# A change to a kernel

A Trainium2 kernel in raw Bass. Each change is traced through the code before it is run; then its result is given, and at the end why.

## The inputs

From the reference program:

~~~python
kernel_name = 'mk_conv_seq_d4_conv_nchw256_r4_8ed606'
~~~

The reference program's inputs, by name, type and shape:

~~~text
x: float32 [16, 64, 16, 16]
L0_conv_wq: float32 [64, 64]
L0_conv_bq: float32 [64]
L0_conv_wk: float32 [64, 64]
L0_conv_bk: float32 [64]
L0_conv_wv: float32 [64, 64]
L0_conv_bv: float32 [64]
L1_conv_w_off: float32 [27, 64, 3, 3]
L1_conv_b_off: float32 [27]
L1_conv_w_dcn: float32 [64, 64, 3, 3]
L1_conv_b_dcn: float32 [64]
L1_conv_gamma: float32 [64]
L1_conv_beta: float32 [64]
L1_conv_running_mean: float32 [64]
L1_conv_running_var: float32 [64]
L2_conv_wq: float32 [64, 64]
L2_conv_bq: float32 [64]
L2_conv_wk: float32 [64, 64]
L2_conv_bk: float32 [64]
L2_conv_wv: float32 [64, 64]
L2_conv_bv: float32 [64]
L2_conv_wp: float32 [64, 64]
L2_conv_bp: float32 [64]
L3_conv_ln1_w: float32 [64]
L3_conv_ln1_b: float32 [64]
L3_conv_dw_w: float32 [3, 3, 1, 64]
L3_conv_dw_b: float32 [64]
L3_conv_lr_dw_w: float32 [5, 1, 64]
L3_conv_lr_dw_b: float32 [64]
L3_conv_lr_g_w: float32 [64, 64]
L3_conv_lr_g_b: float32 [64]
L3_conv_rl_dw_w: float32 [5, 1, 64]
L3_conv_rl_dw_b: float32 [64]
L3_conv_rl_g_w: float32 [64, 64]
L3_conv_rl_g_b: float32 [64]
L3_conv_tb_dw_w: float32 [5, 1, 64]
L3_conv_tb_dw_b: float32 [64]
L3_conv_tb_g_w: float32 [64, 64]
L3_conv_tb_g_b: float32 [64]
L3_conv_bt_dw_w: float32 [5, 1, 64]
L3_conv_bt_dw_b: float32 [64]
L3_conv_bt_g_w: float32 [64, 64]
L3_conv_bt_g_b: float32 [64]
L3_conv_fuse_w: float32 [64, 64]
L3_conv_fuse_b: float32 [64]
L3_conv_ln2_w: float32 [64]
L3_conv_ln2_b: float32 [64]
L3_conv_ff1_w: float32 [256, 64]
L3_conv_ff1_b: float32 [256]
L3_conv_ff2_w: float32 [64, 128]
L3_conv_ff2_b: float32 [64]
~~~

## The kernel

This version passes the check below. Parts that the changes do not touch are left out, as marked.

~~~python
from contextlib import ExitStack
import numpy as np
import concourse.bass as bass
from concourse import mybir
F32 = mybir.dt.float32
F16 = mybir.dt.float16
ALU = mybir.AluOpType
ACT = mybir.ActivationFunctionType
AX_X = mybir.AxisListType.X
IMAGES, C, H, W = 16, 64, 16, 16
PIX = H * W
PAIRS = IMAGES // 2
P = 128
HALVES = PIX // P
HALF_ROWS = H // HALVES
TAPS = 9
AXES = 2 * TAPS
OM = 32
GROUPS = 5
SLOT = 2 * H
SCANS, KS = 4, 5
HID = 2 * C
PW = W + 2
SW = W + 4
UNIT = float(2 ** 12)
BN_EPS, LN_EPS = 1e-5, 1e-6
QK_SCALE = float(C) ** -0.5
PARTS = [
    ("ident", P), ("qk_w", 2 * P), ("qk_b", 2 * P), ("av_w", P + 1), ("off_w", TAPS * 2 * OM), ("off_b", 1),
    ("base", 4 * AXES), ("iota", H), ("dcn_w", TAPS * P), ("bn", 5), ("q_w", P), ("k_w", P), ("v_w", P),
    ("p_w", P), ("v_b", 1), ("q_b", 1), ("k_b", 1), ("p_b", 1), ("ln1", 2), ("dw_w", TAPS), ("dw_b", 1),
    ("scan_w", SCANS * KS), ("scan_b", SCANS), ("gate_w", SCANS * P), ("gate_b", SCANS), ("fuse_w", P),
    ("fuse_b", 1), ("ln2", 2), ("ff1_w", 2 * HID), ("ff1_b", 2), ("ff2_w", C), ("ff2_b", 1),
]
AT, PACK = {}, 0
for _name, _n in PARTS:
    AT[_name] = (PACK, PACK + _n)
    PACK += _n
FIRST = AT["av_w"][0]
EARLY = AT["dcn_w"][0]
SLOTS = 2 * TAPS
PLAN_A = {0: ["qk"], 1: ["attn"], 2: ["attn_norm"], 3: ["attn_t"], 4: ["mix"], 5: ["x1"], 7: ["off"],
          8: ["off_t"], 9: ["hat"], 11: ["abs"], 12: ["hat_y"], 13: ["split"], 15: ["tr0"], 16: ["tr1"],
          17: ["tr2"]}
PLAN_B = {1: ["qk2"], 2: ["v2"], 3: ["logit0"], 4: ["soft0"], 5: ["logit1", "nrm0"], 6: ["soft1"],
          7: ["et0", "nrm1"], 8: ["et1"], 10: ["av", "x3"], 11: ["ln1"], 12: ["dw"], 15: ["gate0"],
          16: ["gate1"]}
PLAN_C = {0: ["scan3", "scan0"], 1: ["scan1"], 2: ["scan2"], 3: ["gated"], 4: ["scan_end"], 6: ["fuse"],
          7: ["ln2"], 9: ["ff0"], 10: ["u0"], 12: ["ff1"], 13: ["u1"], 14: ["ff2"]}
def program(nc, x, par, sel, out):
    ctx = ExitStack()
    with ctx:
        def sb(name, shape, dt=F32):
            return ctx.enter_context(nc.sbuf_tensor("sb_" + name, shape, dt))
        def bank(name):
            return ctx.enter_context(nc.psum_tensor("ps_" + name, [P, 512], F32))
        def sem(name):
            return ctx.enter_context(nc.semaphore(name))
        par_sb = sb("par", [P, PACK])
        sel_sb = sb("sel", [P, 7 * P], F16)
        half = sb("half", [P, 1])
# ... lines 62 to 69 left out
        qk_sb = sb("qk", [P, HALVES, 2, 2, C])
# ... lines 71 to 77 left out
        mix = sb("mix", [P, P])
        mix_b = sb("mix_b", [P, 1])
        x1 = sb("x1", [P, PIX])
        x1_pad = sb("x1_pad", [P, H + 2, PW])
        off = sb("off", [P, P])
# ... lines 83 to 85 left out
        hat = sb("hat", [P, 4, AXES, H])
# ... lines 87 to 95 left out
        v2 = sb("v2", [P, HALVES, P])
# ... lines 97 to 103 left out
        x3 = sb("x3", [P, PIX])
        st1, mv1, sc1 = sb("st1", [P, 6]), sb("mv1", [P, 2]), sb("sc1", [P, 4])
        z_pad = sb("z_pad", [P, H + 2, PW])
        dw_acc = [sb(f"dw_acc{i}", [P, PIX]) for i in range(2)]
        y_pad = sb("y_pad", [P, H + 4, SW])
        gates = sb("gates", [P, SCANS, PIX])
        acc = [[sb(f"acc{d}{i}", [P, PIX]) for i in range(2)] for d in range(SCANS)]
        prod = [sb(f"prod{d}", [P, PIX]) for d in range(SCANS)]
# ... lines 112 to 121 left out
        def part(name, rows=P):
            a, b = AT[name]
            return par_sb[0:rows, a:b]
        def col(name, i=0):
            a = AT[name][0] + i
            return par_sb[:, a:a + 1]
        def image(ap):
            return ap.rearrange("p (h w) -> p h w", h=H)
        yb = [bank(f"yb{h}") for h in range(HALVES)]
# ... lines 131 to 140 left out
        S = {}
        def ev(name):
            if name not in S:
                S[name] = sem(name)
            return S[name]
# ... lines 146 to 162 left out
        def tap(n, k):
            return n * TAPS - TAPS + (k + 1)
        def slot(n, s):
            return n * SLOTS - SLOTS + (s + 1)
        def scan_count(n, j):
            return n * KS - KS + (j + 1)
        def dw_count(n, t):
            return n * (TAPS - 1) - (TAPS - 1) + (t + 1)
        def wait_past(eng, semaphore, value):
            if not isinstance(value, int) or value > 0:
                eng.wait_ge(semaphore, value)
        def once(eng, n, first, semaphore, count):
            if isinstance(n, int) and n == first:
                eng.wait_ge(semaphore, count)
        def settle(eng):
            eng.wait_ge(par_first, 16)
        def schedule(eng, iteration):
            iteration(0, True, False, False, False)
            iteration(1, True, True, False, False)
            iteration(2, True, True, True, False)
            iteration(3, True, True, True, True)
            with eng.Fori(4, PAIRS) as n:
                iteration(n, True, True, True, True)
            iteration(PAIRS, False, True, True, True)
            iteration(PAIRS + 1, False, False, True, True)
            iteration(PAIRS + 2, False, False, False, True)
        def walk(eng, steps_a, steps_b, steps_c, main, n, do_a, do_m, do_b, do_c, last_a):
            after, before, before2 = n + 1, n - 1, n - 2
            if not isinstance(n, int):
                for value in (after, before, before2):
                    eng.lower_val(value)
            for s in range(SLOTS):
                if do_m:
                    main(n, s)
                for step in PLAN_C.get(s, ()):
                    if do_c and step in steps_c:
                        steps_c[step](before2, before if do_b else before2)
                for step in PLAN_A.get(s, ()):
                    if do_a and step in steps_a:
                        steps_a[step](after)
                for step in PLAN_B.get(s, ()):
                    if do_b and step in steps_b:
                        steps_b[step](before)
            if do_a:
                last_a(after)
            if do_m:
                main(n, SLOTS)
        block = ctx.enter_context(nc.Block())
        @block.sync
        def _(sp):
            sp.dma_start(par_sb[:, 0:FIRST], par[:, 0:FIRST]).then_inc(par_first, 16)
            sp.dma_start(x_in[:, :], x[0, :, :]).then_inc(x_loaded, 16)
            sp.dma_start(par_sb[:, FIRST:EARLY], par[:, FIRST:EARLY]).then_inc(par_in, 16)
            sp.dma_start(sel_sb[:, :], sel[:, :]).then_inc(sel_in, 16)
            sp.dma_start(par_sb[:, EARLY:PACK], par[:, EARLY:PACK]).then_inc(par_late, 16)
            def load(n):
                sp.wait_ge(ev("x1_pad_ok"), n)
                sp.dma_start(x_in[:, :], x[n, :, :]).then_inc(x_loaded, 16)
            def store(n):
                sp.wait_ge(ev("y_out_ok"), n)
                sp.dma_start(out[n - 1, :, :], y_out[:, :]).then_inc(stored, 16)
# ... lines 224 to 229 left out
                store(n)
            sp.wait_ge(stored, 16 * PAIRS)
        @block.tensor
        def _(pe):
            ident = part("ident")
            ident16 = sel_sb[:, 0:P]
            def bank_mb(step, n, nb=None):
                RELEASE = {"qk2": "qk2_ok", "v2": "v2_ok", "logit0": "exp_ok0", "logit1": "exp_ok1", "et0": "et_ok0",
                           "et1": "et_ok1", "av": "x3_ok", "gate0": "gate_ok0", "gate1": "gate_ok1", "fuse": "x4_ok",
                           "ff0": "ff_act0", "ff1": "ff_act1", "ff2": "y_out_ok"}
                order = []
                for t in range(SLOTS):
                    order += [("C", q) for q in PLAN_C.get(t, ()) if q in RELEASE]
                    order += [("B", q) for q in PLAN_B.get(t, ()) if q in RELEASE]
                i = [q for _, q in order].index(step)
                own = [j for j in range(i) if order[j][0] == order[i][0]]
                if own and own[-1] != i - 1:
                    wait_past(pe, ev(RELEASE[order[own[-1]][1]]), n)
                me, (prev, what) = order[i][0], order[i - 1]
                wrapped = 1 if i == 0 else 0
                if me == "B":
                    v = n - wrapped if prev == "B" else n - 1 - wrapped
                else:
                    if prev == "C":
                        v = n - wrapped
                    else:
                        v = nb if not wrapped else n
                wait_past(pe, ev(RELEASE[what]), v)
            def qk(n):
                pe.wait_ge(x_loaded, 16 * n)
                pe.wait_ge(ev("x1t_ok"), n - 1)
                for h in range(HALVES):
                    mm = nc.tensor.matmul(ma[:, 2 * P * h:2 * P * (h + 1)], x_in[:, P * h:P * (h + 1)],
                                          part("qk_w"), start=True, stop=True)
                mm.then_inc(ev("qk_mm"), 1)
            def attn(n):
                pe.wait_ge(ev("qk_ok"), n)
                for h in range(HALVES):
                    for b in range(2):
                        mm = nc.tensor.matmul(ma[C * b:C * (b + 1), 0:C], qk_sb[:, h, b, 0, :], qk_sb[:, h, b, 1, :],
                                              start=(h == 0), stop=(h == HALVES - 1))
                mm.then_inc(ev("attn_mm"), 1)
            def attn_t(n):
                settle(pe)
                pe.wait_ge(ev("a_nrm_ok"), n)
                nc.tensor.transpose(ma[0:C, 0:P], a_nrm[:, :], ident).then_inc(ev("at_mm"), 1)
            def mix_step(n):
                once(pe, n, 1, par_in, 16)
                pe.wait_ge(ev("at_ok"), n)
                a, b = AT["av_w"]
                nc.tensor.matmul(ma[:, 0:P], par_sb[0:C, a:b - 1], at_sb[:, :], start=True, stop=True)
                nc.tensor.matmul(ma[:, P:P + 1], at_sb[:, :], par_sb[0:C, b - 1:b], start=True, stop=True)\
                    .then_inc(ev("mix_mm"), 1)
            def x1_step(n):
                pe.wait_ge(ev("mix_ok"), n)
                nc.tensor.matmul(ma[:, 0:PIX], mix[:, :], x_in[:, :], start=True, stop=True).then_inc(ev("x1_mm"), 1)
            def off_step(n):
                pe.wait_ge(ev("x1_pad_ok"), n)
# ... lines 288 to 295 left out
                mm.then_inc(ev("off_mm"), 1)
            def off_t(n):
                pe.wait_ge(ev("off_ok"), n)
                nc.tensor.transpose(ma[:, 0:P], off[:, :], ident).then_inc(ev("pos_mm"), 1)
            def tr(g0, g1, index):
                def step(n):
                    if index == 0:
                        once(pe, n, 1, sel_in, 16)
                        pe.wait_ge(ev("high_ok"), n)
                        pe.wait_ge(ev("low_ok"), n)
                        pe.wait_ge(ev("tanh_ok"), n)
                    else:
                        pe.wait_ge(ev(f"hats_ok{index - 1}"), n)
                    for g in range(g0, g1):
                        for b in range(2):
                            for h in range(HALVES):
                                at = 2 * PIX * (g - g0) + PIX * b + P * h
                                mm = nc.tensor.transpose(ma16[:, at:at + P], parts[:, 2 * h + b, 4 * g:4 * g + 4, :, :],
                                                         ident16)
                    mm.then_inc(ev(f"tr_mm{index}"), 1)
                return step
            def x1_t(n):
                pe.wait_ge(ev("hats_ok2"), n)
                pe.wait_ge(ev("x1_ok"), n)
                for h in range(HALVES):
                    mm = nc.tensor.transpose(ma[:, P * h:P * (h + 1)], x1[:, P * h:P * (h + 1)], ident)
                mm.then_inc(ev("x1t_mm"), 1)
# ... lines 323 to 334 left out
            def conv(n, k):
                pe.wait_ge(ev("smp_ok"), tap(n, k))
                if k == 0:
                    once(pe, n, 1, par_late, 16)
                    pe.wait_ge(ev("x2_ok"), n - 1)
                a = AT["dcn_w"][0] + P * k
                nc.tensor.matmul(cv[:, 0:PIX], par_sb[:, a:a + P], smp[k % 2][:, :],
                                 start=(k == 0), stop=(k == TAPS - 1)).then_inc(ev("conv_mm"), 1)
            def main(n, s):
                if s == SLOTS:
                    conv(n, TAPS - 1)
                    return
                k, h = divmod(s, 2)
                if s + 2 < SLOTS:
                    spread(n, s + 2)
                if s == 0:
                    pe.wait_ge(ev("x1t_ok"), n)
                pe.wait_ge(ev("wt_ok"), slot(n, s))
                if h == 0:
                    wait_past(pe, ev("smp_ok"), tap(n, k - 2))
                for b in range(2):
                    mm = nc.tensor.matmul(sm[k % 2][C * b:C * (b + 1), 0:PIX], x1t[:, h, C * b:C * (b + 1)],
                                          wt[k % 2][h][:, PIX * b:PIX * (b + 1)], start=(h == 0), stop=(h == HALVES - 1))
                if h == 1:
                    mm.then_inc(ev("smp_mm"), 1)
                if h == 1 and k >= 1:
                    conv(n, k - 1)
            def qk2(n):
                pe.wait_ge(ev("x2_ok"), n)
                bank_mb("qk2", n)
                nc.tensor.matmul(mb[:, 0:PIX], part("q_w"), x2[:, :], start=True, stop=True)
                nc.tensor.matmul(mb[:, PIX:2 * PIX], part("k_w"), x2[:, :], start=True, stop=True)\
                    .then_inc(ev("qk2_mm"), 1)
            def v2_step(n):
                bank_mb("v2", n)
                for h in range(HALVES):
                    mm = nc.tensor.matmul(mb[:, P * h:P * (h + 1)], x2[:, P * h:P * (h + 1)], pv_w[:, :],
                                          start=True, stop=True)
                mm.then_inc(ev("v2_mm"), 1)
            def logit(b):
                def step(n):
                    if b == 0:
                        pe.wait_ge(ev("qk2_ok"), n)
                    bank_mb(f"logit{b}", n)
                    for h in range(HALVES):
                        mm = nc.tensor.matmul(mb[:, PIX * h:PIX * (h + 1)], q2[C * b:C * (b + 1), P * h:P * (h + 1)],
                                              k2[C * b:C * (b + 1), :], start=True, stop=True)
                    mm.then_inc(ev(f"logit_mm{b}"), 1)
                return step
            def e_transpose(b):
                def step(n):
                    pe.wait_ge(ev(f"nrm_ok{b}"), n)
                    bank_mb(f"et{b}", n)
                    for j in range(HALVES):
                        for h in range(HALVES):
                            mm = nc.tensor.transpose(mb[:, PIX * j + P * h:PIX * j + P * (h + 1)],
                                                     b_nrm[b][:, h, P * j:P * (j + 1)], ident)
                    mm.then_inc(ev(f"et_mm{b}"), 1)
                return step
            def av(n):
                pe.wait_ge(ev("et_ok1"), n)
                pe.wait_ge(ev("v2_ok"), n)
# ... lines 397 to 402 left out
            def gate(i):
                def step(n):
                    if i == 0:
                        pe.wait_ge(ev("y_ok"), n)
                    bank_mb(f"gate{i}", n)
                    for j in range(2):
                        a = AT["gate_w"][0] + P * (2 * i + j)
                        mm = nc.tensor.matmul(mb[:, PIX * j:PIX * (j + 1)], par_sb[:, a:a + P],
                                              y_pad[:, 2:2 + H, 2:2 + W], start=True, stop=True)
                    mm.then_inc(ev(f"gate_mm{i}"), 1)
                return step
            def fuse(n, nb):
                pe.wait_ge(ev("o_ok"), n)
                bank_mb("fuse", n, nb)
                nc.tensor.matmul(mb[:, 0:PIX], fuse_h[:, :], o_sum[:, :], start=True, stop=True)\
                    .then_inc(ev("fuse_mm"), 1)
            def ff(b):
                def step(n, nb):
                    pe.wait_ge(ev("z2_ok"), n)
                    bank_mb(f"ff{b}", n, nb)
                    a = AT["ff1_w"][0]
                    for j in range(2):
                        mm = nc.tensor.matmul(mb[:, PIX * j:PIX * (j + 1)],
                                              par_sb[C * b:C * (b + 1), a + HID * j:a + HID * (j + 1)],
                                              z2[C * b:C * (b + 1), :], start=True, stop=True)
                    mm.then_inc(ev(f"ff_mm{b}"), 1)
                return step
            def ff2(n, nb):
                bank_mb("ff2", n, nb)
                pe.wait_ge(ev("ff_u0"), n)
# ... lines 433 to 442 left out
            steps_c = {"fuse": fuse, "ff0": ff(0), "ff1": ff(1), "ff2": ff2}
            def last_a(n):
                x1_t(n)
                spread(n, 0)
                spread(n, 1)
            def prepare():
                pe.wait_ge(par_late, 16)
                nc.tensor.matmul(mb[:, 0:P], part("v_w"), part("p_w"), start=True, stop=True)
                nc.tensor.matmul(mb[:, P:P + 1], part("p_w"), col("v_b"), start=True, stop=True).then_inc(prep_mm, 1)
            def iteration(n, do_a, do_m, do_b, do_c):
                if isinstance(n, int) and n == 1:
                    prepare()
                once(pe, n, 2, prep_act, 6)
                walk(pe, steps_a, steps_b, steps_c, main, n, do_a, do_m, do_b, do_c, last_a)
            pe.wait_ge(par_first, 16)
            schedule(pe, iteration)
        @block.scalar
        def _(act):
            def attn(n):
                act.wait_ge(ev("a_neg_ok"), n)
                nc.scalar.activation(a_exp[:, :], ma[:, 0:C], ACT.Exp, bias=a_neg[:, 0:1], scale=QK_SCALE,
                                     accum_out=a_sum[:, 0:1]).then_inc(ev("a_exp_ok"), 1)
            def attn_t(n):
                act.wait_ge(ev("at_mm"), n)
                nc.scalar.activation(at_sb[:, :], ma[0:C, 0:P], ACT.Copy).then_inc(ev("at_ok"), 1)
            def mix_step(n):
                once(act, n, 1, zero_ok, 5)
                act.wait_ge(ev("mix_mm"), n)
                for b in range(2):
                    r = slice(C * b, C * (b + 1))
                    nc.scalar.activation(mix[r, r], ma[r, r], ACT.Copy)
                nc.scalar.activation(mix_b[:, :], ma[:, P:P + 1], ACT.Copy).then_inc(ev("mix_ok"), 1)
            def off_step(n):
                once(act, n, 1, par_in, 16)
                act.wait_ge(ev("off_mm"), n)
                nc.scalar.activation(off[:, :], ma[:, 0:P], ACT.Identity, bias=col("off_b"))\
                    .then_inc(ev("off_ok"), 1)
            def off_t(n):
                act.wait_ge(ev("pos_ok"), n)
                nc.scalar.activation(msk[:, :, :], ma[:, 0:4 * OM].rearrange("p (g m) -> p g m", m=OM)[:, :, AXES:AXES + TAPS],
                                     ACT.Tanh, scale=0.5).then_inc(ev("tanh_ok"), 1)
            def hat_step(n):
                act.wait_ge(ev("dist_ok"), n)
                nc.scalar.activation(hat[:, :, :, :].rearrange("p g a i -> p (g a i)"),
                                     dist[:, :, :].rearrange("p a i -> p (a i)"), ACT.Abs).then_inc(ev("abs_ok"), 1)
            def split(n):
                act.wait_ge(ev("hat_y_ok"), n)
                act.wait_ge(ev("tr_mm2"), n - 1)
                nc.scalar.activation(parts[:, :, 0:AXES, 0, :], hat[:, :, :, :], ACT.Copy)\
                    .then_inc(ev("high_ok"), 1)
            def tr(g0, g1, index):
                def step(n):
                    act.wait_ge(ev(f"tr_mm{index}"), n)
                    k = 2 * PIX * (g1 - g0)
                    nc.scalar.activation(hats[:, g0:g1, :].rearrange("p g q -> p (g q)"), ma16[:, 0:k], ACT.Copy)\
                        .then_inc(ev(f"hats_ok{index}"), 1)
                return step
            def x1_t(n):
                act.wait_ge(ev("x1t_mm"), n)
                nc.scalar.activation(x1t[:, :, :].rearrange("p h c -> p (h c)"), ma[:, 0:PIX], ACT.Copy)\
                    .then_inc(ev("x1t_ok"), 1)
            def samples(n, k):
                act.wait_ge(ev("smp_mm"), tap(n, k))
                nc.scalar.activation(smp[k % 2][:, :], sm[k % 2][:, 0:PIX], ACT.Copy, scale=0.5 / UNIT / UNIT)\
                    .then_inc(ev("smp_ok"), 1)
            def columns(n, k):
                act.wait_ge(ev("xb_mm"), tap(n, k))
                wait_past(act, ev("wt_ok"), slot(n, 2 * k - 3))
                nc.scalar.activation(xe[k % 2][:, :], xb[:, :], ACT.Copy).then_inc(ev("xe_ok"), 1)
            def main(n, s):
                if s == SLOTS:
                    samples(n, TAPS - 1)
                    once(act, n, 1, bn_step, 5)
                    act.wait_ge(ev("conv_mm"), tap(n, TAPS - 1))
                    nc.scalar.activation(x2[:, :], cv[:, 0:PIX], ACT.Relu, bias=bn_s[:, 3:4], scale=bn_s[:, 2:3])\
                        .then_inc(ev("x2_ok"), 1)
                    return
                k, h = divmod(s, 2)
                if h == 0 and k >= 1:
                    samples(n, k - 1)
                if h == 0 and k + 1 < TAPS:
                    columns(n, k + 1)
            def qk2(n):
                act.wait_ge(ev("qk2_mm"), n)
                nc.scalar.activation(q2[:, :], mb[:, 0:PIX], ACT.Identity, bias=col("q_b"))
                nc.scalar.activation(k2[:, :], mb[:, PIX:2 * PIX], ACT.Identity, bias=col("k_b"))\
                    .then_inc(ev("qk2_ok"), 1)
            def soft(b):
                def step(n):
                    act.wait_ge(ev(f"neg_ok{b}"), n)
                    for h in range(HALVES):
                        last = nc.scalar.activation(b_exp[b][:, h, :], mb[:, PIX * h:PIX * (h + 1)], ACT.Exp,
                                                    bias=b_neg[b][:, h:h + 1], scale=QK_SCALE,
                                                    accum_out=b_sum[b][:, h:h + 1])
                    last.then_inc(ev(f"exp_ok{b}"), 1)
                return step
            def e_transpose(b):
                def step(n):
                    act.wait_ge(ev(f"et_mm{b}"), n)
                    nc.scalar.activation(e_t[b][:, :, :].rearrange("p j i -> p (j i)"), mb[:, :], ACT.Copy)\
                        .then_inc(ev(f"et_ok{b}"), 1)
                return step
            def v2_step(n):
                act.wait_ge(ev("v2_mm"), n)
                nc.scalar.activation(v2[:, :, :].rearrange("p h c -> p (h c)"), mb[:, 0:PIX], ACT.Copy)\
                    .then_inc(ev("v2_ok"), 1)
            def gate(i):
                def step(n):
                    act.wait_ge(ev(f"gate_mm{i}"), n)
                    for j in range(2):
                        d = 2 * i + j
                        last = nc.scalar.activation(gates[:, d, :], mb[:, PIX * j:PIX * (j + 1)], ACT.Tanh,
                                                    bias=gate_bh[:, d:d + 1], scale=0.5)
                    last.then_inc(ev(f"gate_ok{i}"), 1)
                return step
            def ff(b):
                def step(n, nb):
                    act.wait_ge(ev(f"ff_mm{b}"), n)
                    nc.scalar.activation(ff_a[b][:, :], mb[:, 0:PIX], ACT.Identity, bias=col("ff1_b", 0))
                    nc.scalar.activation(ff_g[b][:, :], mb[:, PIX:2 * PIX], ACT.Tanh, bias=ff1_bh[:, 0:1], scale=0.5)\
                        .then_inc(ev(f"ff_act{b}"), 1)
                return step
# ... lines 565 to 569 left out
            def prepare():
                act.wait_ge(par_late, 16)
                nc.scalar.mul(fuse_h[:, :], part("fuse_w"), 0.5).then_inc(prep_act, 1)
                nc.scalar.mul(ff2_h[:, :], part("ff2_w"), 0.5).then_inc(prep_act, 1)
                nc.scalar.mul(gate_bh[:, :], part("gate_b"), 0.5).then_inc(prep_act, 1)
                nc.scalar.mul(ff1_bh[:, :], col("ff1_b", 1), 0.5).then_inc(prep_act, 1)
                act.wait_ge(prep_mm, 1)
                nc.scalar.activation(pv_w[:, :], mb[:, 0:P], ACT.Copy).then_inc(prep_act, 1)
                nc.scalar.activation(pv_b[:, :], mb[:, P:P + 1], ACT.Identity, bias=col("p_b")).then_inc(prep_act, 1)
            def iteration(n, do_a, do_m, do_b, do_c):
                if isinstance(n, int) and n == 1:
                    prepare()
                once(act, n, 2, prep_act, 6)
                walk(act, steps_a, steps_b, steps_c, main, n, do_a, do_m, do_b, do_c, last_a)
            def last_a(n):
                x1_t(n)
                columns(n, 0)
            schedule(act, iteration)
        @block.vector
        def _(dve):
            def qk(n):
                dve.wait_ge(ev("qk_mm"), n)
                nc.vector.tensor_tensor(qk_sb[:, :, :, :, :].rearrange("p h b k c -> p h (b k c)"),
                                        ma[:, :].rearrange("p (h c) -> p h c", h=HALVES),
                                        part("qk_b").unsqueeze(1).to_broadcast([P, HALVES, 2 * P]),
                                        ALU.add).then_inc(ev("qk_ok"), 1)
            def attn(n):
                dve.wait_ge(ev("attn_mm"), n)
                nc.vector.tensor_reduce(a_max[:, :], ma[:, 0:C], AX_X, ALU.max).then_inc(ev("a_max_ok"), 1)
                dve.wait_ge(ev("a_max_ok"), n)
                nc.vector.tensor_scalar(a_neg[:, :], a_max[:, :], -QK_SCALE, None, ALU.mult)\
                    .then_inc(ev("a_neg_ok"), 1)
            def attn_norm(n):
                dve.wait_ge(ev("a_exp_ok"), n)
                nc.vector.reciprocal(a_rec[:, :], a_sum[:, :]).then_inc(ev("a_rec_ok"), 1)
                dve.wait_ge(ev("a_rec_ok"), n)
                nc.vector.tensor_scalar(a_nrm[:, :], a_exp[:, :], a_rec[:, 0:1], None, ALU.mult)\
                    .then_inc(ev("a_nrm_ok"), 1)
            def x1_step(n):
                dve.wait_ge(ev("x1_mm"), n)
                nc.vector.scalar_tensor_tensor(out=x1[:, :], in0=ma[:, 0:PIX], scalar=mix_b[:, 0:1], in1=x_in[:, :],
                                               op0=ALU.add, op1=ALU.add).then_inc(ev("x1_ok"), 1)
                nc.vector.scalar_tensor_tensor(out=x1_pad[:, 1:1 + H, 1:1 + W], in0=image(ma[:, 0:PIX]),
                                               scalar=mix_b[:, 0:1], in1=image(x_in[:, :]),
                                               op0=ALU.add, op1=ALU.add).then_inc(ev("x1_pad_ok"), 1)
            def off_t(n):
                once(dve, n, 1, par_in, 16)
                dve.wait_ge(ev("pos_mm"), n)
# ... lines 618 to 622 left out
            def hat_step(n):
                dve.wait_ge(ev("tanh_ok"), n)
                nc.vector.tensor_scalar(msk[:, :, :], msk[:, :, :], 1.0, None, ALU.add).then_inc(ev("msk_ok"), 1)
            def hat_y(n):
                dve.wait_ge(ev("abs_ok"), n)
                nc.vector.tensor_scalar(hat[:, :, :, :], hat[:, :, :, :], UNIT, 0.0, ALU.subtract, ALU.min)\
# ... lines 629 to 635 left out
                last.then_inc(ev("hat_y_ok"), 1)
            def main(n, s):
                if s + 1 < SLOTS:
                    weights(n, s + 1)
            def weights(n, s):
                k, h = divmod(s, 2)
                dve.wait_ge(ev("yb_mm"), slot(n, s))
                if h == 0:
                    dve.wait_ge(ev("xe_ok"), tap(n, k))
                nc.vector.tensor_tensor(wt[k % 2][h][:, :], yb[h][:, :], xe[k % 2][:, :], ALU.mult)\
                    .then_inc(ev("wt_ok"), 1)
            def logit(b):
                def step(n):
                    dve.wait_ge(ev(f"logit_mm{b}"), n)
                    nc.vector.tensor_reduce(b_max[b][:, :], mb[:, :].rearrange("p (h j) -> p h j", h=HALVES), AX_X,
                                            ALU.max).then_inc(ev(f"max_ok{b}"), 1)
                    dve.wait_ge(ev(f"max_ok{b}"), n)
                    nc.vector.tensor_scalar(b_neg[b][:, :], b_max[b][:, :], -QK_SCALE, None, ALU.mult)\
                        .then_inc(ev(f"neg_ok{b}"), 1)
                return step
            def soft(b):
                def step(n):
                    dve.wait_ge(ev(f"exp_ok{b}"), n)
                    nc.vector.reciprocal(b_rec[b][:, :], b_sum[b][:, :]).then_inc(ev(f"rec_ok{b}"), 1)
                    dve.wait_ge(ev(f"rec_ok{b}"), n)
                    for h in range(HALVES):
                        last = nc.vector.tensor_scalar(b_nrm[b][:, h, :], b_exp[b][:, h, :], b_rec[b][:, h:h + 1], None,
                                                       ALU.mult)
                    last.then_inc(ev(f"nrm_ok{b}"), 1)
                return step
            def stats(src, st, mv, n, st_ok, mv_ok):
                nc.vector.bn_stats(st[:, :], src[:, :]).then_inc(ev(st_ok), 1)
                settle(dve)
                dve.wait_ge(ev(st_ok), n)
                nc.vector.bn_aggr(mv[:, :], st[:, :]).then_inc(ev(mv_ok), 1)
            def x3_step(n):
                dve.wait_ge(ev("x3_mm"), n)
                nc.vector.scalar_tensor_tensor(out=x3[:, :], in0=mb[:, 0:PIX], scalar=pv_b[:, 0:1], in1=x2[:, :],
                                               op0=ALU.add, op1=ALU.add).then_inc(ev("x3_ok"), 1)
                dve.wait_ge(ev("x3_ok"), n)
                stats(x3, st1, mv1, n, "st1_ok", "mv1_ok")
            def ln1(n):
                dve.wait_ge(ev("h1_ok"), n)
                nc.vector.tensor_scalar(z_pad[:, 1:1 + H, 1:1 + W], image(x3[:, :]), sc1[:, 2:3], sc1[:, 3:4],
                                        ALU.mult, ALU.subtract).then_inc(ev("z_ok"), 1)
            def dw(n):
                src = lambda t: z_pad[:, t // 3:t // 3 + H, t % 3:t % 3 + W]
                dve.wait_ge(ev("z_ok"), n)
                nc.vector.tensor_scalar(image(dw_acc[0][:, :]), src(0), col("dw_w", 0), col("dw_b"), ALU.mult, ALU.add)\
                    .then_inc(ev("dw_step"), 1)
                for t in range(1, TAPS):
                    dve.wait_ge(ev("dw_step"), dw_count(n, t - 1))
                    to = image(dw_acc[t % 2][:, :]) if t < TAPS - 1 else y_pad[:, 2:2 + H, 2:2 + W]
                    nc.vector.scalar_tensor_tensor(out=to, in0=src(t), scalar=col("dw_w", t),
                                                   in1=image(dw_acc[(t - 1) % 2][:, :]), op0=ALU.mult, op1=ALU.add)\
                        .then_inc(ev("dw_step" if t < TAPS - 1 else "y_ok"), 1)
            def window(d, j):
                return y_pad[:, 2:2 + H, j:j + W] if d < 2 else y_pad[:, j:j + H, 2:2 + W]
            def scan_conv(n, d, base):
                a = d * KS
                nc.vector.tensor_scalar(image(acc[d][0][:, :]), window(d, 0), col("scan_w", a), col("scan_b", d),
                                        ALU.mult, ALU.add).then_inc(ev(f"scan{d}"), 1)
                for j in range(1, KS):
                    dve.wait_ge(ev(f"scan{d}"), scan_count(n, j - 1))
                    nc.vector.scalar_tensor_tensor(out=image(acc[d][j % 2][:, :]), in0=window(d, j),
                                                   scalar=col("scan_w", a + j), in1=image(acc[d][(j - 1) % 2][:, :]),
                                                   op0=ALU.mult, op1=ALU.add).then_inc(ev(f"scan{d}"), 1)
            def gated(n, d):
                dve.wait_ge(ev(f"scan{d}"), scan_count(n, KS - 1))
                dve.wait_ge(ev(f"gate_ok{d // 2}"), n)
                nc.vector.scalar_tensor_tensor(out=prod[d][:, :], in0=gates[:, d, :], scalar=1.0,
                                               in1=acc[d][(KS - 1) % 2][:, :], op0=ALU.add, op1=ALU.mult)\
                    .then_inc(ev(f"prod{d}"), 1)
            def scan(d):
                def step(n, nb):
                    if d == 0:
                        dve.wait_ge(ev("y_ok"), n)
                    scan_conv(n, d, 0)
                return step
            def gated_all(n, nb):
                gated(n, 0)
                gated(n, 1)
                gated(n, 2)
                gated(n, 3)
            def fuse(n, nb):
                dve.wait_ge(ev("fuse_mm"), n)
                nc.vector.scalar_tensor_tensor(out=x4[:, :], in0=mb[:, 0:PIX], scalar=col("fuse_b"), in1=x3[:, :],
                                               op0=ALU.add, op1=ALU.add).then_inc(ev("x4_ok"), 1)
                dve.wait_ge(ev("x4_ok"), n)
                stats(x4, st2, mv2, n, "st2_ok", "mv2_ok")
            def ln2(n, nb):
                dve.wait_ge(ev("h2_ok"), n)
                nc.vector.tensor_scalar(z2[:, :], x4[:, :], sc2[:, 2:3], sc2[:, 3:4], ALU.mult, ALU.subtract)\
                    .then_inc(ev("z2_ok"), 1)
            def ff(b):
                def step(n, nb):
                    dve.wait_ge(ev(f"ff_act{b}"), n)
                    nc.vector.scalar_tensor_tensor(out=ff_u[b][:, :], in0=ff_g[b][:, :], scalar=1.0, in1=ff_a[b][:, :],
                                                   op0=ALU.add, op1=ALU.mult).then_inc(ev(f"ff_u{b}"), 1)
                return step
            def ff2(n, nb):
                dve.wait_ge(ev("out_mm"), n)
                dve.wait_ge(stored, 16 * n - 16)
                nc.vector.scalar_tensor_tensor(out=y_out[:, :], in0=mb[:, 0:PIX], scalar=col("ff2_b"), in1=x4[:, :],
                                               op0=ALU.add, op1=ALU.add).then_inc(ev("y_out_ok"), 1)
            steps_a = {"qk": qk, "attn": attn, "attn_norm": attn_norm, "x1": x1_step, "off_t": off_t,
                       "hat": hat_step, "hat_y": hat_y}
            steps_b = {"logit0": logit(0), "logit1": logit(1), "nrm0": soft(0), "nrm1": soft(1),
                       "x3": x3_step, "ln1": ln1, "dw": dw}
            steps_c = {"scan0": scan(0), "scan1": scan(1), "scan2": scan(2), "gated": gated_all, "fuse": fuse,
                       "ln2": ln2, "u0": ff(0), "u1": ff(1), "ff2": ff2}
            def iteration(n, do_a, do_m, do_b, do_c):
                once(dve, n, 2, par_late, 16)
                once(dve, n, 2, prep_act, 6)
                walk(dve, steps_a, steps_b, steps_c, main, n, do_a, do_m, do_b, do_c, last_a)
            def last_a(n):
                weights(n, 0)
            nc.vector.memset(mix[:, :], 0.0).then_inc(zero_ok, 1)
            nc.vector.memset(z_pad[:, :, :], 0.0).then_inc(zero_ok, 1)
            nc.vector.memset(y_pad[:, :, :], 0.0).then_inc(zero_ok, 1)
            nc.vector.memset(parts[:, :, AXES:4 * GROUPS, :, :], 0.0).then_inc(zero_ok, 1)
            nc.vector.memset(x1_pad[:, :, :], 0.0).then_inc(zero_ok, 1)
            dve.wait_ge(zero_ok, 5)
            dve.wait_ge(par_first, 16)
            schedule(dve, iteration)
        @block.gpsimd
        def _(pool):
            def hat_step(n):
                once(pool, n, 1, par_in, 16)
                pool.wait_ge(ev("pos_ok"), n)
                nc.gpsimd.tensor_tensor(dist[:, :, :], pos[:, :].unsqueeze(2).to_broadcast([P, 4 * AXES, H]),
                                        part("iota").unsqueeze(1).to_broadcast([P, 4 * AXES, H]), ALU.subtract)\
                    .then_inc(ev("dist_ok"), 1)
            def split(n):
                pool.wait_ge(ev("high_ok"), n)
                nc.gpsimd.tensor_tensor(parts[:, :, 0:AXES, 1, :], hat[:, :, :, :], parts[:, :, 0:AXES, 0, :],
                                        ALU.subtract).then_inc(ev("low_ok"), 1)
            def norm(src_mv, scl, gain, mv_ok, var_ok, rstd_ok, g_ok, h_ok):
                def step(n, *_):
                    settle(pool)
                    pool.wait_ge(ev(mv_ok), n)
                    nc.gpsimd.tensor_scalar(scl[:, 0:1], src_mv[:, 1:2], LN_EPS, 1.0, ALU.add, ALU.mult)\
                        .then_inc(ev(var_ok), 1)
                    pool.wait_ge(ev(var_ok), n)
                    nc.gpsimd.tensor_tensor(scl[:, 1:2], scl[:, 0:1], half[:, :], ALU.pow).then_inc(ev(rstd_ok), 1)
                    pool.wait_ge(ev(rstd_ok), n)
                    nc.gpsimd.tensor_tensor(scl[:, 2:3], scl[:, 1:2], col(gain, 0), ALU.mult).then_inc(ev(g_ok), 1)
                    settle(pool)
                    pool.wait_ge(ev(g_ok), n)
                    nc.gpsimd.tensor_scalar(scl[:, 3:4], src_mv[:, 0:1], scl[:, 2:3], col(gain, 1), ALU.mult,
                                            ALU.subtract).then_inc(ev(h_ok), 1)
                return step
            def scan3(n, nb):
                d = 3
                settle(pool)
                pool.wait_ge(ev("y_ok"), n)
                a = d * KS
                nc.gpsimd.tensor_scalar(image(acc[d][0][:, :]), y_pad[:, 0:H, 2:2 + W], col("scan_w", a),
                                        col("scan_b", d), ALU.mult, ALU.add).then_inc(ev(f"scan{d}"), 1)
                for j in range(1, KS):
                    nc.gpsimd.tensor_scalar(image(g_tmp[j % 2][:, :]), y_pad[:, j:j + H, 2:2 + W], col("scan_w", a + j),
                                            0.0, ALU.mult, ALU.add).then_inc(ev("term"), 1)
                    pool.wait_ge(ev("term"), n * (KS - 1) - (KS - 1) + j)
                    pool.wait_ge(ev(f"scan{d}"), scan_count(n, j - 1))
                    nc.gpsimd.tensor_tensor(acc[d][j % 2][:, :], acc[d][(j - 1) % 2][:, :], g_tmp[j % 2][:, :], ALU.add)\
                        .then_inc(ev(f"scan{d}"), 1)
            def scan_end(n, nb):
                pool.wait_ge(ev("prod1"), n)
                nc.gpsimd.tensor_tensor(o_a[:, :], prod[0][:, :], prod[1][:, :], ALU.add).then_inc(ev("o_a"), 1)
                pool.wait_ge(ev("prod3"), n)
                nc.gpsimd.tensor_tensor(o_b[:, :], prod[2][:, :], prod[3][:, :], ALU.add).then_inc(ev("o_b"), 1)
                pool.wait_ge(ev("o_b"), n)
                pool.wait_ge(ev("o_a"), n)
                nc.gpsimd.tensor_tensor(o_sum[:, :], o_a[:, :], o_b[:, :], ALU.add).then_inc(ev("o_ok"), 1)
            steps_a = {"hat": hat_step, "split": split}
            steps_b = {"x3": norm(mv1, sc1, "ln1", "mv1_ok", "var1_ok", "rstd1_ok", "g1_ok", "h1_ok")}
            steps_c = {"fuse": norm(mv2, sc2, "ln2", "mv2_ok", "var2_ok", "rstd2_ok", "g2_ok", "h2_ok"),
                       "scan3": scan3, "scan_end": scan_end}
            def prepare():
                pool.wait_ge(par_late, 16)
                nc.gpsimd.tensor_scalar(bn_s[:, 0:1], col("bn", 1), BN_EPS, 1.0, ALU.add, ALU.mult)\
                    .then_inc(bn_step, 1)
                pool.wait_ge(bn_step, 1)
                nc.gpsimd.tensor_tensor(bn_s[:, 1:2], bn_s[:, 0:1], half[:, :], ALU.pow).then_inc(bn_step, 1)
                pool.wait_ge(bn_step, 2)
                nc.gpsimd.tensor_tensor(bn_s[:, 2:3], bn_s[:, 1:2], col("bn", 0), ALU.mult).then_inc(bn_step, 1)
                nc.gpsimd.tensor_tensor(bn_s[:, 4:5], col("bn", 4), col("bn", 2), ALU.subtract).then_inc(bn_step, 1)
                pool.wait_ge(bn_step, 4)
                nc.gpsimd.tensor_scalar(bn_s[:, 3:4], bn_s[:, 4:5], bn_s[:, 2:3], col("bn", 3), ALU.mult, ALU.add)\
                    .then_inc(bn_step, 1)
            def iteration(n, do_a, do_m, do_b, do_c):
                if isinstance(n, int) and n == 1:
                    prepare()
                walk(pool, steps_a, steps_b, steps_c, lambda n, s: None, n, do_a, do_m, do_b, do_c,
                     lambda n: None)
            nc.gpsimd.memset(half[:, :], -0.5).then_inc(half_ok, 1)
            pool.wait_ge(half_ok, 1)
            schedule(pool, iteration)
def _pack(a):
    f = np.float32
    wt = lambda w: np.ascontiguousarray(w.T)
    def twice(m):
        k, n = m.shape
        out = np.zeros((2, k, 2, n), f)
        out[0, :, 0], out[1, :, 1] = m, m
        return out.reshape(2 * k, 2 * n)
    def both(v):
        v = np.asarray(v).reshape(C, -1)
        return np.concatenate([v, v], 0)
    def spread(v):
        return np.broadcast_to(np.asarray(v).reshape(1, -1), (P, np.asarray(v).size))
# ... lines 847 to 898 left out
def kernel(**inputs):
# ... lines 900 to 908 left out
    args = [nc.dram_tensor(n, v.shape, mybir.dt.from_np(v.dtype), kind="ExternalInput").ap() for n, v in arrays.items()]
    args.append(nc.dram_tensor("out_y", (PAIRS, P, PIX), F32, kind="ExternalOutput").ap())
# ... lines 911 to 914 left out
~~~

## The check

Each version is built for the chip and then run in the instruction-level simulator with its race detector on. The run must end, and the outputs must be finite and agree with the reference within bounds. A version can fail by a data race, a semaphore race, a deadlock, NaN or inf, wrong values, a read of memory that it has not written, or a refusal by the build. The simulator fills memory that was never written with NaN and refuses most reads of bytes that still belong to an earlier tile.

## Change 1, to the kernel above

~~~diff
--- before.py
+++ after.py
@@ -39,14 +39,12 @@
 FIRST = AT["av_w"][0]
 EARLY = AT["dcn_w"][0]
 SLOTS = 2 * TAPS
-PLAN_A = {0: ["qk"], 1: ["attn"], 2: ["attn_norm"], 3: ["attn_t"], 4: ["mix"], 5: ["x1"], 7: ["off"],
-          8: ["off_t"], 9: ["hat"], 11: ["abs"], 12: ["hat_y"], 13: ["split"], 15: ["tr0"], 16: ["tr1"],
-          17: ["tr2"]}
-PLAN_B = {1: ["qk2"], 2: ["v2"], 3: ["logit0"], 4: ["soft0"], 5: ["logit1", "nrm0"], 6: ["soft1"],
-          7: ["et0", "nrm1"], 8: ["et1"], 10: ["av", "x3"], 11: ["ln1"], 12: ["dw"], 15: ["gate0"],
-          16: ["gate1"]}
-PLAN_C = {0: ["scan3", "scan0"], 1: ["scan1"], 2: ["scan2"], 3: ["gated"], 4: ["scan_end"], 6: ["fuse"],
-          7: ["ln2"], 9: ["ff0"], 10: ["u0"], 12: ["ff1"], 13: ["u1"], 14: ["ff2"]}
+PLAN = {
+    "pe": {0: ['qk'], 1: ['attn', 'qk2'], 2: ['v2'], 3: ['attn_t', 'logit0'], 4: ['mix'], 5: ['x1', 'logit1'], 6: ['fuse'], 7: ['off', 'et0'], 8: ['off_t', 'et1'], 9: ['ff0'], 10: ['av'], 12: ['ff1'], 14: ['ff2'], 15: ['tr0', 'gate0'], 16: ['tr1', 'gate1'], 17: ['tr2']},
+    "act": {1: ['attn', 'qk2'], 2: ['v2'], 3: ['attn_t'], 4: ['mix', 'soft0'], 6: ['soft1'], 7: ['off', 'et0'], 8: ['off_t', 'et1'], 9: ['ff0'], 11: ['abs'], 12: ['ff1'], 13: ['split'], 15: ['tr0', 'gate0'], 16: ['tr1', 'gate1'], 17: ['tr2']},
+    "dve": {0: ['scan0', 'qk'], 1: ['scan1', 'attn'], 2: ['scan2', 'attn_norm'], 3: ['gated0', 'gated1', 'gated2', 'gated3', 'logit0'], 5: ['x1', 'logit1', 'nrm0'], 6: ['fuse'], 7: ['ln2', 'nrm1'], 8: ['off_t'], 9: ['hat'], 10: ['u0', 'x3'], 11: ['ln1'], 12: ['hat_y', 'dw0'], 13: ['u1', 'dw1'], 14: ['ff2', 'dw2']},
+    "pool": {0: ['scan3'], 4: ['scan_end'], 6: ['fuse'], 9: ['hat'], 10: ['x3'], 13: ['split']},
+}
 def program(nc, x, par, sel, out):
     ctx = ExitStack()
     with ctx:
@@ -186,7 +184,7 @@
             iteration(PAIRS, False, True, True, True)
             iteration(PAIRS + 1, False, False, True, True)
             iteration(PAIRS + 2, False, False, False, True)
-        def walk(eng, steps_a, steps_b, steps_c, main, n, do_a, do_m, do_b, do_c, last_a):
+        def walk(eng, plan, steps_a, steps_b, steps_c, main, n, do_a, do_m, do_b, do_c, last_a):
             after, before, before2 = n + 1, n - 1, n - 2
             if not isinstance(n, int):
                 for value in (after, before, before2):
@@ -194,17 +192,15 @@
             for s in range(SLOTS):
                 if do_m:
                     main(n, s)
-                for step in PLAN_C.get(s, ()):
-                    if do_c and step in steps_c:
+                for step in plan.get(s, ()):
+                    if step in steps_a:
+                        if do_a:
+                            steps_a[step](after)
+                    elif step in steps_b:
+                        if do_b:
+                            steps_b[step](before)
+                    elif do_c:
                         steps_c[step](before2, before if do_b else before2)
-                for step in PLAN_A.get(s, ()):
-                    if do_a and step in steps_a:
-                        steps_a[step](after)
-                for step in PLAN_B.get(s, ()):
-                    if do_b and step in steps_b:
-                        steps_b[step](before)
-            if do_a:
-                last_a(after)
             if do_m:
                 main(n, SLOTS)
         block = ctx.enter_context(nc.Block())
@@ -239,8 +235,8 @@
                            "ff0": "ff_act0", "ff1": "ff_act1", "ff2": "y_out_ok"}
                 order = []
                 for t in range(SLOTS):
-                    order += [("C", q) for q in PLAN_C.get(t, ()) if q in RELEASE]
-                    order += [("B", q) for q in PLAN_B.get(t, ()) if q in RELEASE]
+                    order += [("C" if q in ("fuse", "ff0", "ff1", "ff2") else "B", q)
+                              for q in PLAN["pe"].get(t, ()) if q in RELEASE]
                 i = [q for _, q in order].index(step)
                 own = [j for j in range(i) if order[j][0] == order[i][0]]
                 if own and own[-1] != i - 1:
@@ -453,7 +449,7 @@
                 if isinstance(n, int) and n == 1:
                     prepare()
                 once(pe, n, 2, prep_act, 6)
-                walk(pe, steps_a, steps_b, steps_c, main, n, do_a, do_m, do_b, do_c, last_a)
+                walk(pe, PLAN["pe"], steps_a, steps_b, steps_c, main, n, do_a, do_m, do_b, do_c, last_a)
             pe.wait_ge(par_first, 16)
             schedule(pe, iteration)
         @block.scalar
@@ -580,7 +576,7 @@
                 if isinstance(n, int) and n == 1:
                     prepare()
                 once(act, n, 2, prep_act, 6)
-                walk(act, steps_a, steps_b, steps_c, main, n, do_a, do_m, do_b, do_c, last_a)
+                walk(act, PLAN["act"], steps_a, steps_b, steps_c, main, n, do_a, do_m, do_b, do_c, last_a)
             def last_a(n):
                 x1_t(n)
                 columns(n, 0)
@@ -678,17 +674,22 @@
                 dve.wait_ge(ev("h1_ok"), n)
                 nc.vector.tensor_scalar(z_pad[:, 1:1 + H, 1:1 + W], image(x3[:, :]), sc1[:, 2:3], sc1[:, 3:4],
                                         ALU.mult, ALU.subtract).then_inc(ev("z_ok"), 1)
-            def dw(n):
-                src = lambda t: z_pad[:, t // 3:t // 3 + H, t % 3:t % 3 + W]
-                dve.wait_ge(ev("z_ok"), n)
-                nc.vector.tensor_scalar(image(dw_acc[0][:, :]), src(0), col("dw_w", 0), col("dw_b"), ALU.mult, ALU.add)\
-                    .then_inc(ev("dw_step"), 1)
-                for t in range(1, TAPS):
-                    dve.wait_ge(ev("dw_step"), dw_count(n, t - 1))
-                    to = image(dw_acc[t % 2][:, :]) if t < TAPS - 1 else y_pad[:, 2:2 + H, 2:2 + W]
-                    nc.vector.scalar_tensor_tensor(out=to, in0=src(t), scalar=col("dw_w", t),
-                                                   in1=image(dw_acc[(t - 1) % 2][:, :]), op0=ALU.mult, op1=ALU.add)\
-                        .then_inc(ev("dw_step" if t < TAPS - 1 else "y_ok"), 1)
+            def dw(part_of):
+                def step(n):
+                    for t in range(3 * part_of, 3 * part_of + 3):
+                        source = z_pad[:, t // 3:t // 3 + H, t % 3:t % 3 + W]
+                        if t == 0:
+                            dve.wait_ge(ev("z_ok"), n)
+                            nc.vector.tensor_scalar(image(dw_acc[0][:, :]), source, col("dw_w", 0), col("dw_b"),
+                                                    ALU.mult, ALU.add).then_inc(ev("dw_step"), 1)
+                        else:
+                            to = image(dw_acc[t % 2][:, :]) if t < TAPS - 1 else y_pad[:, 2:2 + H, 2:2 + W]
+                            dve.wait_ge(ev("dw_step"), dw_count(n, t - 1))
+                            nc.vector.scalar_tensor_tensor(out=to, in0=source, scalar=col("dw_w", t),
+                                                           in1=image(dw_acc[(t - 1) % 2][:, :]), op0=ALU.mult,
+                                                           op1=ALU.add)\
+                                .then_inc(ev("dw_step" if t < TAPS - 1 else "y_ok"), 1)
+                return step
             def window(d, j):
                 return y_pad[:, 2:2 + H, j:j + W] if d < 2 else y_pad[:, j:j + H, 2:2 + W]
             def scan_conv(n, d, base):
@@ -700,23 +701,19 @@
                     nc.vector.scalar_tensor_tensor(out=image(acc[d][j % 2][:, :]), in0=window(d, j),
                                                    scalar=col("scan_w", a + j), in1=image(acc[d][(j - 1) % 2][:, :]),
                                                    op0=ALU.mult, op1=ALU.add).then_inc(ev(f"scan{d}"), 1)
-            def gated(n, d):
-                dve.wait_ge(ev(f"scan{d}"), scan_count(n, KS - 1))
-                dve.wait_ge(ev(f"gate_ok{d // 2}"), n)
-                nc.vector.scalar_tensor_tensor(out=prod[d][:, :], in0=gates[:, d, :], scalar=1.0,
-                                               in1=acc[d][(KS - 1) % 2][:, :], op0=ALU.add, op1=ALU.mult)\
-                    .then_inc(ev(f"prod{d}"), 1)
+            def gated(d):
+                def step(n, nb):
+                    dve.wait_ge(ev(f"scan{d}"), scan_count(n, KS - 1))
+                    dve.wait_ge(ev(f"gate_ok{d // 2}"), n)
+                    nc.vector.scalar_tensor_tensor(out=prod[d][:, :], in0=gates[:, d, :], scalar=1.0,
+                                                   in1=acc[d][(KS - 1) % 2][:, :], op0=ALU.add, op1=ALU.mult)\
+                        .then_inc(ev(f"prod{d}"), 1)
+                return step
             def scan(d):
                 def step(n, nb):
-                    if d == 0:
-                        dve.wait_ge(ev("y_ok"), n)
+                    dve.wait_ge(ev("y_ok"), n)
                     scan_conv(n, d, 0)
                 return step
-            def gated_all(n, nb):
-                gated(n, 0)
-                gated(n, 1)
-                gated(n, 2)
-                gated(n, 3)
             def fuse(n, nb):
                 dve.wait_ge(ev("fuse_mm"), n)
                 nc.vector.scalar_tensor_tensor(out=x4[:, :], in0=mb[:, 0:PIX], scalar=col("fuse_b"), in1=x3[:, :],
@@ -741,13 +738,14 @@
             steps_a = {"qk": qk, "attn": attn, "attn_norm": attn_norm, "x1": x1_step, "off_t": off_t,
                        "hat": hat_step, "hat_y": hat_y}
             steps_b = {"logit0": logit(0), "logit1": logit(1), "nrm0": soft(0), "nrm1": soft(1),
-                       "x3": x3_step, "ln1": ln1, "dw": dw}
-            steps_c = {"scan0": scan(0), "scan1": scan(1), "scan2": scan(2), "gated": gated_all, "fuse": fuse,
+                       "x3": x3_step, "ln1": ln1, "dw0": dw(0), "dw1": dw(1), "dw2": dw(2)}
+            steps_c = {"scan0": scan(0), "scan1": scan(1), "scan2": scan(2), "gated0": gated(0), "gated1": gated(1), "gated2": gated(2),
+                       "gated3": gated(3), "fuse": fuse,
                        "ln2": ln2, "u0": ff(0), "u1": ff(1), "ff2": ff2}
             def iteration(n, do_a, do_m, do_b, do_c):
                 once(dve, n, 2, par_late, 16)
                 once(dve, n, 2, prep_act, 6)
-                walk(dve, steps_a, steps_b, steps_c, main, n, do_a, do_m, do_b, do_c, last_a)
+                walk(dve, PLAN["dve"], steps_a, steps_b, steps_c, main, n, do_a, do_m, do_b, do_c, last_a)
             def last_a(n):
                 weights(n, 0)
             nc.vector.memset(mix[:, :], 0.0).then_inc(zero_ok, 1)
@@ -800,8 +798,10 @@
                     nc.gpsimd.tensor_tensor(acc[d][j % 2][:, :], acc[d][(j - 1) % 2][:, :], g_tmp[j % 2][:, :], ALU.add)\
                         .then_inc(ev(f"scan{d}"), 1)
             def scan_end(n, nb):
+                pool.wait_ge(ev("prod0"), n)
                 pool.wait_ge(ev("prod1"), n)
                 nc.gpsimd.tensor_tensor(o_a[:, :], prod[0][:, :], prod[1][:, :], ALU.add).then_inc(ev("o_a"), 1)
+                pool.wait_ge(ev("prod2"), n)
                 pool.wait_ge(ev("prod3"), n)
                 nc.gpsimd.tensor_tensor(o_b[:, :], prod[2][:, :], prod[3][:, :], ALU.add).then_inc(ev("o_b"), 1)
                 pool.wait_ge(ev("o_b"), n)
@@ -826,7 +826,7 @@
             def iteration(n, do_a, do_m, do_b, do_c):
                 if isinstance(n, int) and n == 1:
                     prepare()
-                walk(pool, steps_a, steps_b, steps_c, lambda n, s: None, n, do_a, do_m, do_b, do_c,
+                walk(pool, PLAN["pool"], steps_a, steps_b, steps_c, lambda n, s: None, n, do_a, do_m, do_b, do_c,
                      lambda n: None)
             nc.gpsimd.memset(half[:, :], -0.5).then_inc(half_ok, 1)
             pool.wait_ge(half_ok, 1)
~~~

### Trace

1. The hunks, in order.
 - Constants: `PLAN_A`, `PLAN_B`, `PLAN_C` become one `PLAN` per engine. "dw" becomes "dw0", "dw1", "dw2" in slots 12, 13, 14, and "gated" becomes four names.
 - `walk`: takes `plan`, one loop over `plan.get(s, ())` dispatches on the step dictionaries, and the lines `if do_a:` / `last_a(after)` are removed.
 - `bank_mb`: builds `order` from `PLAN["pe"]`; touches the waits that guard `mb`.
 - PE, ACT, DVE, Pool `iteration`: pass their plan.
 - `dw(part_of)`: three taps per step; `z_pad`, `dw_acc`, `y_pad`, `dw_step`, `y_ok`.
 - `gated(d)` and `scan(d)`: one step each; `scan` waits for `y_ok` for every d.
 - `scan_end`: adds waits for `prod0` and `prod2`.

2. Does the merged plan keep the slot order? The old walk at one slot did C, then A, then B. DVE slot 0: scan0 (C), qk (A): `['scan0', 'qk']`. Slot 5: x1 (A), logit1, nrm0 (B): the same. Slot 10: u0 (C), x3 (B): the same. PE slot 1: attn (A), qk2 (B); slot 15: tr0, gate0: the same. ACT slot 7: off, et0; slot 4: mix, soft0, where the soft0 entry is B: the same. Pool slots 0, 4, 6, 9, 10, 13 hold scan3, scan_end, fuse, hat, x3, split. The order is unchanged for the printed steps. The PE and ACT `steps_a` and `steps_b` definitions are left out in whole or part.

3. `bank_mb`: the old list by slot was qk2, v2, logit0, logit1, fuse, et0, et1, ff0, av, ff1, ff2, gate0, gate1. The new list filters `PLAN["pe"]` by `q in RELEASE` and gives that same sequence, with "C" for fuse, ff0, ff1, ff2. The waits on `mb` come out with the same values.

4. `dw` in three parts: part 0 runs t = 0, 1, 2; part 1 runs 3, 4, 5; part 2 runs 6, 7, 8. Each t ≥ 1 waits `dw_step` for `dw_count(n, t - 1)`; for n = 1, t = 8 that is 8 - 8 + 8 = 8, and eight increments (t = 0 to 7) meet it. Tap 8 writes `y_pad` and raises `y_ok`, in DVE slot 14; gate0 on PE waits `y_ok` in slot 15. Could tap 8 overwrite `y_pad` while Pool's scan3 of the image before still reads it? The DVE ran gated3 in slot 3 of the same iteration, behind `dve.wait_ge(ev(f"scan{d}"), scan_count(n, KS - 1))` for d = 3, and scan3's last add waits its last "term". That read is over.

5. `gated` and `scan_end`: `prod0` and `prod2` each receive one increment per image, from `gated(0)` and `gated(2)`, so the added Pool waits at n are satisfiable. The extra `y_ok` waits in scan1 and scan2 repeat a value already reached. Nothing is lost here.

6. The removed call. `last_a(after)` stood after the slot loop. On PE it was `x1_t(n)`, `spread(n, 0)`, `spread(n, 1)`; on ACT `x1_t(n)`, `columns(n, 0)`; on DVE `weights(n, 0)`. Is any of it reached by another road? `PLAN["pe"]` ends at `17: ['tr2']`; `PLAN["act"]` ends at `17: ['tr2']`; DVE's last slot is `14: ['ff2', 'dw2']`. No plan names x1_t, a spread or a weights step. PE's `main` spreads s + 2, so slots 2 to 17; ACT's `main` calls `columns(n, k + 1)`, so k = 1 to 8; DVE's `main` calls `weights(n, s + 1)`, so s = 1 to 17. Slots 0 and 1 and column 0 have no other caller among the printed lines. `last_a` is still passed to `walk` but never used.

7. Waits that go with the removed block. `x1t_ok` is raised by one printed line, in ACT's `x1_t`, after `x1t_mm` from PE's `x1_t`. Neither function is called any more, so `x1t_ok` stays at 0. It is waited for in PE `main` at s = 0, `pe.wait_ge(ev("x1t_ok"), n)`, and in PE `qk`, `pe.wait_ge(ev("x1t_ok"), n - 1)`.

8. Iteration 0 by hand: do_a only, after = 1. PE `qk(1)` waits `x1t_ok` ≥ 0 and passes. The A chain for image 1 proceeds through tr2, and ACT raises `hats_ok2` to 1. Then the walk ends with nothing further, where formerly image 1 was primed.

9. Iteration 1, n = 1, do_a and do_m. PE runs `prepare()`, then `main(1, 0)`: `spread(1, 2)`, whose body is left out, then `x1t_ok` ≥ 1. The value is 0 and no instruction raises it. PE halts there at the latest. Everything behind it in PE's stream, `qk(2)` and all later matmuls, never issues.

10. The other engines in iteration 1. DVE `main(1, 0)` calls `weights(1, 1)`, which waits `yb_mm` for slot(1, 1) = 18 - 18 + 2 = 2. At most the one spread of slot 2 could precede PE's halt, so even one increment per spread gives 1. ACT `main(1, 0)` calls `columns(1, 1)`, which waits `xb_mm` for tap(1, 1) = 9 - 9 + 2 = 2; at most the one column of that spread could have come. After its prepare, Pool waits in `hat_step(2)` for `pos_ok` 2, which follows PE's off_t of image 2. SP waits for `y_out_ok` or later pad counts, and finally `stored`, which the stores must raise. Nothing frees PE.

11. Could a race be met before the halt? PE's `x1_t` also carried `pe.wait_ge(ev("hats_ok2"), n)`, the printed order between ACT's last copy into `hats` and the spreads. With it gone, `spread(1, 2)` might read `hats` unordered, if it reads before any wait of its own. Slot 2 has h = 0 and so uses `yb[0]` again after slot 0; whether it first waits for `wt_ok` of slot 0, which would now block too, is in left-out lines. This race is possible only.

12. Could the build stop first? In `walk` the final branch indexes `steps_c[step]` for any name not in a or b. DVE and Pool names all appear in their printed dictionaries. PE and ACT dictionaries are partly left out, so no refusal follows from what is printed.

13. Weighing. The re-plan, the `dw` split, the `gated` split and the `mb` waits all hold. The dropped `last_a` call leaves `x1t_ok` at 0 with PE waiting for 1 in iteration 1, on every schedule. The unordered read of `hats` is a lesser possibility resting on unseen lines. The forecast is a hang.

Verdict before the run: it deadlocks (chance of passing: 2 in 100).

### Result

The version deadlocked.

~~~text
DeadlockException: Deadlock detected!
simulate(): machine quiescent with 18 timeline(s) still parked — deadlock:
  core 0 I-1493: parked on SemWait { wait: SyncWait { sync_type: semaphore, id: 146, ant_name: Some("xb_mm"), wait_mode: sem_ge_imm, wait_value: Some(2), wait_reg: None }, receive_overhead_ns: 8 }
  core 0 I-167: parked on SemWait { wait: SyncWait { sync_type: semaphore, id: 147, ant_name: Some("xe_ok"), wait_mode: sem_ge_imm, wait_value: Some(1), wait_reg: None }, receive_overhead_ns: 29 }
  core 0 I-2025: parked on SemWait { wait: SyncWait { sync_type: semaphore, id: 151, ant_name: Some("yb_mm"), wait_mode: sem_ge_imm, wait_value: Some(2), wait_reg: None }, receive_overhead_ns: 7 }
  core 0 I-2963: parked on SemWait { wait: SyncWait { sync_type: semaphore, id: 129, ant_name: Some("pos_ok"), wait_mode: sem_ge_imm, wait_value: Some(2), wait_reg: None }, receive_overhead_ns: 35 }
[cut]
~~~

## Trying a fix

Steps 6 and 10 found this: `last_a` is never called. The message's `xb_mm` 2 is ACT's `columns(1, 1)`, `yb_mm` 2 DVE's `weights(1, 1)`, `pos_ok` 2 Pool's `hat_step(2)`. `xe_ok` 1 is likely PE's `spread(1, 2)`, stopped before `x1t_ok`; the list is cut.

~~~diff
--- before.py
+++ after.py
@@ -202,4 +202,6 @@
                     elif do_c:
                         steps_c[step](before2, before if do_b else before2)
+            if do_a:
+                last_a(after)
             if do_m:
                 main(n, SLOTS)
~~~

With `last_a(after)` back between slot 17 and `main(n, SLOTS)`, each engine again primes the next image, so column 0, weights 0 and 1 and `x1t_ok` exist before iteration 1 needs them. The per-engine plans and split steps stay. `dw0` to `dw2` keep their order and `dw_step` counts, and the added `prod0` and `prod2` waits can be met. The remaining risk is a second fault that the deadlock hid, which the printed lines do not show; a pass is expected. Chance of passing: 94 in 100.

The patched version passed the check.

The run confirms that the dropped call was the fault; the patched version was not run on a chip. The patch cures it by restoring the two removed lines, and keeps the rest of the change. Two phrases of the forecast are false. "each engine again primes": Pool's `last_a` is an empty lambda. "weights 0 and 1": the call restores spreads 0 and 1 and `weights(n, 0)`, while `main(n, 0)` computes weights 1. Placing `xe_ok` in `spread` is a guess at left-out lines.

## Why change 1 failed

The rule is that the increments a wait counts on must come from instructions that the program contains and that do not themselves stand behind that wait. Before the change, `walk` supplied the priming work by calling `last_a(after)` between the slot loop and `main(n, SLOTS)`. Here the increments of `x1t_ok` are absent from the program, so a chip would hang as well (not run). The rule comes from the code and the message; the Trainium skill's page on debugging hangs lists unsatisfiable semaphore waits as a usual cause.

The trace in hindsight. The forecast of a hang was right, and steps 6 to 9 decided it. Step 2's closing words, "The order is unchanged for the printed steps", are too broad: on DVE, `dw` taps 3 to 8 now issue after `u1` in slot 13, and taps 6 to 8 after `ff2` in slot 14, where all nine used to issue in slot 12. That played no part in the failure, and the patched version keeps the new order. Step 13's "with PE waiting for 1" is likely inexact: the only printed wait for `xe_ok` is on DVE, which is parked on `yb_mm`, so the parked `xe_ok` wait is probably PE's, ahead of its wait for `x1t_ok`. Step 9's "at the latest" allows for that. Step 10's count of at most one increment per spread was a guess, since `spread` is left out. Steps 11 and 12 also rested on left-out lines. The result settles step 12: the program was built and simulated. The patched version again calls `x1_t` with its `hats_ok2` wait ahead of the spreads.

To carry over. When a loop driver shared by several engines is rewritten, check that the work of every callback passed to it is still issued, by that call or from another place, and for each dropped call list the semaphores it raised and the first wait that needs them.
